# A change to a kernel

A Trainium2 kernel in Tile for eight cores. Each change is traced through the code before it is run; then its result is given, and at the end why.

## The inputs

From the reference program:

~~~python
kernel_name = 'mk_xattn_ffn_d2_seqx_r8_82fae3'
~~~

The reference program's inputs, by name, type and shape, before any split over the cores:

~~~text
x: bfloat16 [64, 128, 128]
ctx_1024: bfloat16 [64, 120, 128]
L0_xattn_W: bfloat16 [128, 128]
L0_xattn_b: bfloat16 [128]
L0_ffn_gate_w: bfloat16 [128, 8]
L0_ffn_sh_gate: bfloat16 [128, 256]
L0_ffn_sh_up: bfloat16 [128, 256]
L0_ffn_sh_down: bfloat16 [256, 128]
L0_ffn_rt_gate: bfloat16 [8, 128, 256]
L0_ffn_rt_up: bfloat16 [8, 128, 256]
L0_ffn_rt_down: bfloat16 [8, 256, 128]
L1_xattn_Wq: bfloat16 [128, 128]
L1_xattn_bq: bfloat16 [128]
L1_xattn_Wk: bfloat16 [128, 128]
L1_xattn_bk: bfloat16 [128]
L1_xattn_Wv: bfloat16 [128, 128]
L1_xattn_bv: bfloat16 [128]
L1_ffn_W_in: bfloat16 [2040, 128]
L1_ffn_b_in: bfloat16 [2040]
L1_ffn_W_out: bfloat16 [128, 2040]
~~~

## The kernel

This version passes the check below.

~~~python
import numpy as np
from concourse import mybir
from concourse.libnrt import PhysicalAddress, get_dma_mask_from_physical, logical_to_physical_core_id
N_GROUPS = 2
GT = 4
M = 120
BIG = 2.0**30
def input_shard_spec():
    s = (("core_a", "core_b", "hbm"), None, None)
    return {"x": s, "ctx_1024": s}
def _tree_tables():
    inner = np.zeros((128, 128), np.float32)
    leaf = np.zeros((128, 128), np.float32)
    for n in range(255):
        col = inner[:, n] if n < 127 else leaf[:, n - 127]
        k, rights = n, 0
        while k:
            up, right = (k - 1) // 2, (k - 1) % 2
            col[up] = BIG if right else -BIG
            rights += right
            k = up
        col[127] = -BIG * rights
    return inner, leaf
def kernel(tc, ins, outs):
    nc = tc.nc
    f32, bf16, fp16 = mybir.dt.float32, mybir.dt.bfloat16, mybir.dt.float16
    Act, Alu, AX = mybir.ActivationFunctionType, mybir.AluOpType, mybir.AxisListType
    out = outs[0]
    V, S, T, G = nc.vector, nc.scalar, nc.tensor, nc.gpsimd
    tree_i, tree_l = _tree_tables()
    sel = np.zeros((128, 8, 128), np.float32)
    for e in range(8):
        sel[e, e, :] = 1.0
    np_bf, np_h = mybir.dt.np(bf16), mybir.dt.np(fp16)
    eye = np.eye(128, dtype=np.float32)
    ident_dram = nc.inline_tensor(eye.astype(np_bf), name="ident")
    identh_dram = nc.inline_tensor(eye.astype(np_h), name="identh")
    tri_dram = nc.inline_tensor(np.concatenate([tree_i, tree_l], axis=1).astype(np_bf), name="tri")
    sel_dram = nc.inline_tensor(sel.reshape(128, 1024).astype(np_bf), name="sel")
    rank8 = np.tile(8.0 - np.arange(8, dtype=np.float32), (128, 4, 1))
    rank_dram = nc.inline_tensor(rank8.reshape(128, 32), name="rank8")
    import contextlib
    with contextlib.ExitStack() as stack:
        wp = stack.enter_context(tc.sbuf_pool(name="weights", bufs=1))
        sp = stack.enter_context(tc.sbuf_pool(name="work", bufs=2))
        pp = stack.enter_context(tc.psum_pool(name="psum", bufs=4))
        ps = stack.enter_context(tc.psum_pool(name="psum_small", bufs=2))
        pa = stack.enter_context(tc.psum_pool(name="psum_acc", bufs=2))
        xin = [wp.tile([128, GT, 128], bf16, name=f"xin{g}") for g in range(2)]
        ctx = [wp.tile([M, GT, 132], bf16, name=f"ctx{g}") for g in range(2)]
        ident = wp.tile([128, 128], bf16, name="ident")
        idh = wp.tile([128, 128], fp16, name="idh")
        w0 = wp.tile([128, 128], bf16, name="w0")
        vecs = wp.tile([128, 3], bf16, name="vecs")
        wqkv = wp.tile([128, 3, 128], bf16, name="wqkv")
        bv4 = wp.tile([1, 512], bf16, name="bv4")
        gw = wp.tile([128, 8], bf16, name="gw")
        sel_t = wp.tile([128, 1024], bf16, name="sel_t")
        tri = wp.tile([128, 256], bf16, name="tri")
        rank = wp.tile([128, 4, 8], f32, name="rank")
        shg = wp.tile([128, 256], bf16, name="shg")
        shu = wp.tile([128, 256], bf16, name="shu")
        shd = wp.tile([128, 2, 128], bf16, name="shd")
        rtg = wp.tile([128, 8, 256], bf16, name="rtg")
        rtu = wp.tile([128, 8, 256], bf16, name="rtu")
        rtd = wp.tile([128, 16, 128], bf16, name="rtd")
        win_i = wp.tile([128, 8, 128], bf16, name="win_i")
        win_l = wp.tile([128, 8, 128], bf16, name="win_l")
        wout = wp.tile([128, 2040], bf16, name="wout")
        bin8 = wp.tile([128, 256], bf16, name="bin8")
        G.memset(bin8[:], 0.0)
        def load(q, dst, src):
            q.dma_start(out=dst, in_=src)
        def load_x(q, g):
            src = ins["x"][4 * g : 4 * g + 4].rearrange("(q c) (k s) h -> (c k) q (s h)", c=2, s=2)
            load(q, xin[g][:].rearrange("p (q s) h -> p q (s h)", s=2), src)
        def load_ctx(q, g):
            load(q, ctx[g][:, :, 0:128], ins["ctx_1024"][4 * g : 4 * g + 4].rearrange("b m h -> m b h"))
        Q = nc.sync
        load_x(Q, 0)
        load_ctx(S, 0)
        load(Q, ident[:], ident_dram[:, :])
        load(S, w0[:], ins["L0_xattn_W"][:, :])
        load(Q, idh[:], identh_dram[:, :])
        load(Q, vecs[:, 0:1], ins["L0_xattn_b"].rearrange("(h o) -> h o", o=1))
        load_x(Q, 1)
        load_ctx(Q, 1)
        load(Q, gw[:], ins["L0_ffn_gate_w"][:, :])
        load(Q, rank[:], rank_dram[:, :].rearrange("p (a b) -> p a b", a=4))
        load(Q, sel_t[:], sel_dram[:, :])
        load(Q, shg[:], ins["L0_ffn_sh_gate"][:, :])
        load(Q, shu[:], ins["L0_ffn_sh_up"][:, :])
        load(Q, rtg[:], ins["L0_ffn_rt_gate"].rearrange("e h i -> h e i"))
        load(Q, rtu[:], ins["L0_ffn_rt_up"].rearrange("e h i -> h e i"))
        load(Q, shd[:], ins["L0_ffn_sh_down"].rearrange("(c i) h -> i c h", c=2))
        load(Q, rtd[:], ins["L0_ffn_rt_down"].rearrange("e (c i) h -> i (e c) h", c=2))
        for i, k in enumerate(("L1_xattn_bq", "L1_xattn_bk")):
            load(Q, vecs[:, i + 1 : i + 2], ins[k].rearrange("(h o) -> h o", o=1))
        for i, k in enumerate(("L1_xattn_Wq", "L1_xattn_Wk", "L1_xattn_Wv")):
            load(Q, wqkv[:, i, :], ins[k][:, :])
        bv_src = ins["L1_xattn_bv"].rearrange("(o h) -> o h", o=1).unsqueeze(1).broadcast_to([1, 4, 128])
        load(Q, bv4[:].rearrange("p (a b) -> p a b", a=4), bv_src)
        wv = ins["L1_ffn_W_in"].rearrange("(p n) d -> n p d", p=8)
        load(Q, win_i[0:127], wv[0:127])
        load(Q, win_l[:], wv[127:255])
        load(Q, wout[:], ins["L1_ffn_W_out"][:, :])
        load(Q, bin8[0:8, 0:255], ins["L1_ffn_b_in"].rearrange("(p n) -> p n", p=8))
        load(Q, tri[:], tri_dram[:, :])
        tri_i = tri[:, 0:128]
        tri_l = tri[:, 128:256]
        mhalf = wp.tile([128, GT], f32, name="mhalf")
        G.memset(mhalf[:], -0.5)
        for g in range(2):
            G.memset(ctx[g][:, :, 128:129], 1.0)
        def psum(pool, dt=f32, n=512):
            return pool.tile([128, n], dt, name="ps" if pool is ps else "pb")
        ctxT = [wp.tile([128, 4 * M], bf16, name=f"ctxT{g}") for g in range(2)]
        cwT = [wp.tile([128, 4 * M], fp16, name=f"cwT{g}") for g in range(2)]
        b0rep = wp.tile([128, 128], bf16, name="b0rep")
        bqrep = wp.tile([128, 128], fp16, name="bqrep")
        bk32 = wp.tile([128, 1], f32, name="bk32")
        wqT = wp.tile([128, 128], bf16, name="wqT")
        kpT = [wp.tile([128, 4 * M], fp16, name=f"kpT{g}") for g in range(2)]
        mT = [wp.tile([128, 4 * M], fp16, name=f"mT{g}") for g in range(2)]
        vp = [wp.tile([M, 4, 132], fp16, name=f"vp{g}") for g in range(2)]
        hots = [wp.tile([128, GT, 128], bf16, name=f"hot{g}") for g in range(2)]
        pTs = [wp.tile([M, 2, 320], fp16, name=f"pT{i}") for i in range(4)]
        for i in range(4):
            G.memset(pTs[i][:], 0.0)
        for g in range(2):
            G.memset(vp[g][:, :, 128:129], 1.0)
            G.memset(hots[g][:], 0.0)
        def prep_l0(g, pool):
            t = psum(pool, bf16, 1024)
            for b in range(4):
                T.transpose(t[:, b * M : (b + 1) * M], ctx[g][:, b, 0:128], ident[0:M, 0:M])
            S.copy(out=ctxT[g][:], in_=t[:, 0 : 4 * M])
            if g == 0:
                V.tensor_copy(out=b0rep[:], in_=vecs[:, 0:1].broadcast_to([128, 128]))
            t = psum(pool)
            T.matmul(t[:, 0 : 4 * M], w0[:], ctxT[g][:], start=True, stop=True)
            S.copy(out=cwT[g][:], in_=t[:, 0 : 4 * M])
        scale = float(1.0 / np.sqrt(np.float32(128.0)))
        ones = wp.tile([1, M], bf16, name="ones")
        G.memset(ones[:], 1.0)
        def prep_l1(g, pool):
            if g == 0:
                V.tensor_copy(out=bqrep[:], in_=vecs[:, 1:2].broadcast_to([128, 128]))
                V.tensor_scalar(out=bk32[:], in0=vecs[:, 2:3], scalar1=scale, scalar2=None, op0=Alu.mult)
                t = psum(pool, bf16, 1024)
                T.transpose(t[:, 0:128], wqkv[:, 0, :], ident[:])
                S.copy(out=wqT[:], in_=t[:, 0:128])
            t = psum(pool)
            T.matmul(t[:, 0 : 4 * M], wqkv[:, 1, :], ctxT[g][:], start=True, stop=True)
            S.activation(out=kpT[g][:], in_=t[:, 0 : 4 * M], func=Act.Identity, bias=bk32[:], scale=scale)
            t = psum(pool)
            T.matmul(t[:, 0 : 4 * M], wqT[:], kpT[g][:], start=True, stop=True)
            S.copy(out=mT[g][:], in_=t[:, 0 : 4 * M])
            t = psum(pool)
            T.matmul(t[0:M, :], ones[:], bv4[:], start=True, stop=False, skip_group_check=True)
            for j in range(4):
                T.matmul(
                    t[0:M, j * 128 : j * 128 + 128], ctxT[g][:, j * M : (j + 1) * M], wqkv[:, 2, :],
                    start=False, stop=True, skip_group_check=True,
                )
            S.copy(out=vp[g][:, :, 0:128], in_=t[0:M, :].rearrange("p (a b) -> p a b", a=4))
        wiT = wp.tile([128, 8, 128], bf16, name="wiT")
        wlT = wp.tile([128, 8, 128], bf16, name="wlT")
        woTi = wp.tile([128, 8, 128], bf16, name="woTi")
        woTl = wp.tile([128, 8, 128], bf16, name="woTl")
        G.memset(wiT[:, :, 127:128], 0.0)
        G.memset(woTi[:], 0.0)
        thr = wp.tile([128, 8], f32, name="thr")
        bin_i = wp.tile([128, 8], f32, name="bin_i")
        bin_l = wp.tile([128, 8], f32, name="bin_l")
        G.memset(thr[:], -1.0)
        G.memset(bin_i[:], 0.0)
        def prep_tree(pool):
            t = psum(pool, bf16, 1024)
            for p in range(8):
                T.transpose(t[:, p * 128 : p * 128 + 127], win_i[0:127, p, :], ident[0:127, 0:127])
            S.copy(out=wiT[:, :, 0:127], in_=t[:].rearrange("p (a b) -> p a b", a=8)[:, :, 0:127])
            t = psum(pool, bf16, 1024)
            for p in range(8):
                T.transpose(t[:, p * 128 : p * 128 + 128], win_l[:, p, :], ident[:])
            S.copy(out=wlT[:].rearrange("p a b -> p (a b)"), in_=t[:])
            t = psum(pool, bf16, 1024)
            for p in range(8):
                T.transpose(t[0:127, p * 128 : p * 128 + 128], wout[:, p * 255 : p * 255 + 127], ident[:])
            S.copy(out=woTi[0:127].rearrange("p a b -> p (a b)"), in_=t[0:127])
            t = psum(pool, bf16, 1024)
            for p in range(8):
                T.transpose(t[:, p * 128 : p * 128 + 128], wout[:, p * 255 + 127 : p * 255 + 255], ident[:])
            S.copy(out=woTl[:].rearrange("p a b -> p (a b)"), in_=t[:])
            t = psum(pool, bf16, 1024)
            T.transpose(t[0:127, 0:128], bin8[:, 0:127], ident[:])
            T.transpose(t[:, 128:256], bin8[:, 127:255], ident[:])
            V.tensor_scalar(out=thr[0:127], in0=t[0:127, 0:8], scalar1=-1.0, scalar2=None, op0=Alu.mult)
            V.tensor_copy(out=bin_i[0:127], in_=t[0:127, 0:8])
            V.tensor_copy(out=bin_l[:], in_=t[:, 128:136])
        group = [0]
        def tile(shape, dt, name):
            big = name in ("mk", "xe", "x1", "x2", "x3", "hotT", "xs", "xsT")
            return sp.tile(shape, dt, name=f"{name}_{group[0]}", bufs=1 if big else 6 if name == "ae" else 2)
        def layernorm(src, xn):
            st = tile([128, 2, 6], f32, "st")
            mv = tile([128, 2, 2], f32, "mv")
            for j in range(2):
                V.bn_stats(out=st[:, j, :], in_=src[j])
            for j in range(2):
                V.bn_aggr(out=mv[:, j, :], in_=st[:, j, :])
            rs = tile([128, 2], f32, "rs")
            ve = tile([128, 2], f32, "ve")
            V.tensor_scalar_add(out=ve[:], in0=mv[:, :, 1], scalar1=1e-5)
            G.tensor_tensor(out=rs[:], in0=ve[:], in1=mhalf[:, 0:2], op=Alu.pow)
            for j in range(2):
                V.tensor_scalar(
                    out=xn[j], in0=src[j], scalar1=mv[:, j, 0:1], scalar2=rs[:, j : j + 1],
                    op0=Alu.subtract, op1=Alu.mult,
                )
        def transposed(xn, xT, pool):
            t = psum(pool, fp16, 256)
            for j in range(2):
                T.transpose(t[:, j * 128 : j * 128 + 128], xn[j], idh[:])
            S.copy(out=xT, in_=t[:])
        def pair(t, q):
            return [t[:, 2 * q + j, :] for j in range(2)]
        def normed_T(g, x, pool):
            group[0] = g
            xn = tile([128, GT, 128], fp16, "xn")
            xT = tile([128, 512], fp16, "xT")
            for q in range(2):
                layernorm(pair(x, q), pair(xn, q))
                transposed(pair(xn, q), xT[:, 256 * q : 256 * q + 256], pool)
            return xn, xT
        def att_pair(g, q, src, keyT, biasT, repl, vals, res, pool):
            group[0] = g
            xn = tile([128, 2, 128], fp16, "axn")
            layernorm(src, [xn[:, j, :] for j in range(2)])
            yield
            group[0] = g
            t = psum(pool, fp16, 256)
            tv = t[:].rearrange("p (c s k) -> p c s k", c=2, s=2)
            for s in range(2):
                T.transpose(tv[:, :, s, :], xn[:, s, :], idh[:])
            xT = tile([128, 256], fp16, "axT")
            S.copy(out=xT[:], in_=t[:])
            yield
            group[0] = g
            sc = psum(pool, f32, 256)
            for c in range(2):
                o = sc[:, c * 128 : c * 128 + M]
                m = slice((2 * q + c) * M, (2 * q + c + 1) * M)
                T.matmul(o, xT[:, c * 128 : c * 128 + 128], keyT[g][:, m], start=True, stop=False)
                T.matmul(o, repl[:], biasT[g][:, m], start=False, stop=True)
            sc3 = sc[:].rearrange("p (a b) -> p a b", a=2)
            mx = tile([128, 2], f32, "mx")
            V.tensor_reduce(out=mx[:], in_=sc3[:, :, 0:M], axis=AX.X, op=Alu.max, negate=True)
            pr = tile([128, 2, 128], fp16, "pr")
            for c in range(2):
                S.activation(out=pr[:, c, 0:M], in_=sc3[:, c, 0:M], func=Act.Exp, bias=mx[:, c : c + 1])
            yield
            group[0] = g
            t = psum(pool, fp16, 256)
            for c in range(2):
                T.transpose(t[0:M, c * 128 : c * 128 + 128], pr[:, c, 0:M], idh[:])
            pT = pTs[2 * g + q]
            S.copy(
                out=pT[:, :, 0:256].rearrange("p c (s n) -> p c s n", s=2)[:, :, :, 0:64],
                in_=t[0:M, :].rearrange("p (c s k) -> p c s k", c=2, s=2),
            )
            pTf = pT[:].rearrange("p c n -> p (c n)")
            yield
            group[0] = g
            o = psum(pool)
            for s in range(2):
                for c in range(2):
                    T.matmul(
                        o[:, s * 256 : s * 256 + 129], pTf[:, c * 256 + s * 128 : c * 256 + s * 128 + 128],
                        vals[g][:, 2 * q + c, 0:129], start=c == 0, stop=c == 1,
                    )
            o3 = o[:].rearrange("p (a b) -> p a b", a=2)
            ri = tile([128, 2], f32, "ri")
            V.reciprocal(out=ri[:], in_=o3[:, :, 128])
            for s in range(2):
                V.scalar_tensor_tensor(
                    out=res[:, 2 * q + s, :], in0=o3[:, s, 0:128], scalar=ri[:, s : s + 1], in1=src[s],
                    op0=Alu.mult, op1=Alu.add,
                )
            yield
        def attention(g, x, keyT, biasT, repl, vals, name, pool):
            group[0] = g
            res = tile([128, GT, 128], f32, name)
            pairs = [att_pair(g, q, pair(x, q), keyT, biasT, repl, vals, res, pool) for q in range(2)]
            for _ in zip(*pairs):
                pass
            return res
        def glu(gp, up, name):
            th = tile([128, 512], fp16, "th")
            S.activation(out=th[:], in_=gp[:], func=Act.Tanh, scale=0.5)
            a = tile([128, 512], f32, "ga")
            V.scalar_tensor_tensor(out=a[:], in0=th[:], scalar=1.0, in1=gp[:], op0=Alu.add, op1=Alu.mult)
            r = tile([128, 512], bf16, name)
            V.scalar_tensor_tensor(out=r[:], in0=a[:], scalar=0.5, in1=up[:], op0=Alu.mult, op1=Alu.mult)
            return r
        def moe_head(g, x, pool):
            xn, xT = normed_T(g, x, pool)
            lg = psum(pool)
            for j in range(GT):
                T.matmul(lg[:, 8 * j : 8 * j + 8], xT[:, j * 128 : j * 128 + 128], gw[:], start=True, stop=True)
            l3 = lg[:, 0:32].rearrange("p (a b) -> p a b", a=GT)
            top = tile([128, GT], f32, "top")
            V.tensor_reduce(out=top[:], in_=l3, axis=AX.X, op=Alu.max)
            eq = tile([128, GT, 8], f32, "eq")
            V.tensor_tensor(out=eq[:], in0=l3, in1=top[:].unsqueeze(2).broadcast_to([128, GT, 8]), op=Alu.is_ge)
            V.tensor_tensor(out=eq[:], in0=eq[:], in1=rank[:], op=Alu.mult)
            first = tile([128, GT], f32, "first")
            V.tensor_reduce(out=first[:], in_=eq[:], axis=AX.X, op=Alu.max)
            hot = hots[g]
            V.tensor_tensor(out=hot[:, :, 0:8], in0=eq[:], in1=first[:].unsqueeze(2).broadcast_to([128, GT, 8]), op=Alu.is_equal)
            sg = tile([128, GT], f32, "sg")
            S.activation(out=sg[:], in_=top[:], func=Act.Tanh, scale=0.5)
            V.tensor_scalar(out=sg[:], in0=sg[:], scalar1=0.5, scalar2=0.5, op0=Alu.mult, op1=Alu.add)
            xs = tile([128, GT, 128], fp16, "xs")
            for j in range(GT):
                V.tensor_scalar(out=xs[:, j, :], in0=xn[:, j, :], scalar1=sg[:, j : j + 1], scalar2=None, op0=Alu.mult)
            t = psum(pool, bf16, 1024)
            for j in range(GT):
                T.transpose(t[:, j * 128 : j * 128 + 128], hot[:, j, :], ident[:])
            hotT = tile([128, 512], bf16, "hotT")
            S.copy(out=hotT[:], in_=t[:, 0:512])
            xsT = tile([128, 512], fp16, "xsT")
            for q in range(2):
                transposed(pair(xs, q), xsT[:, 256 * q : 256 * q + 256], pool)
            return xT, xsT, hotT
        def moe_body(g, x, heads):
            group[0] = g
            xT, xsT, hotT = heads
            mk = tile([128, 8, 512], bf16, "mk")
            xe = tile([128, 8, 512], fp16, "xe")
            acc = pa.tile([128, 512], f32, name="acc")
            def down(a, w, first, last):
                for j in range(GT):
                    T.matmul(
                        acc[:, j * 128 : j * 128 + 128], a[:, j * 128 : j * 128 + 128], w,
                        start=first and j == 0, stop=last, skip_group_check=True,
                    )
            acts = []
            for c in range(2):
                gp, up = psum(pp), psum(pp)
                cs = slice(128 * c, 128 * c + 128)
                T.matmul(gp[:], shg[:, cs], xT[:], start=True, stop=True)
                T.matmul(up[:], shu[:, cs], xT[:], start=True, stop=True)
                acts.append(glu(gp, up, "act"))
            for e in range(8):
                t = psum(pp)
                T.matmul(t[:], sel_t[:, e * 128 : e * 128 + 128], hotT[:], start=True, stop=True)
                S.copy(out=mk[:, e, :], in_=t[:])
                (G if e % 4 == 3 else V).tensor_tensor(out=xe[:, e, :], in0=xsT[:], in1=mk[:, e, :], op=Alu.mult)
            for c in range(2):
                down(acts[c], shd[:, c, :], c == 0, False)
            yield
            group[0] = g
            for c in range(2):
                gp, up = psum(pp), psum(pp)
                cs = slice(128 * c, 128 * c + 128)
                for e in range(8):
                    T.matmul(gp[:], rtg[:, e, cs], xe[:, e, :], start=e == 0, stop=e == 7)
                for e in range(8):
                    T.matmul(up[:], rtu[:, e, cs], xe[:, e, :], start=e == 0, stop=e == 7)
                a = glu(gp, up, "act")
                for e in range(8):
                    ae = tile([128, 512], bf16, "ae")
                    (G if e % 4 == 3 else V).tensor_tensor(out=ae[:], in0=a[:], in1=mk[:, e, :], op=Alu.mult)
                    down(ae, rtd[:, 2 * e + c, :], False, c == 1 and e == 7)
            res = tile([128, GT, 128], f32, "x2")
            V.tensor_tensor(out=res[:].rearrange("p a b -> p (a b)"), in0=acc[:], in1=x[:].rearrange("p a b -> p (a b)"), op=Alu.add)
            x2[g] = res
            yield
        def tree(g, x, xT, dst):
            group[0] = g
            acc = pa.tile([128, 512], f32, name="acc")
            for p in range(8):
                pool = ps if p % 3 == 2 else pp
                li, ll = psum(pool), psum(pool)
                T.matmul(li[:], wiT[:, p, :], xT[:], start=True, stop=False, skip_group_check=True)
                T.matmul(ll[:], wlT[:, p, :], xT[:], start=True, stop=False)
                dec = tile([128, 512], bf16, "dec")
                V.tensor_scalar(out=dec[:], in0=li[:], scalar1=thr[:, p : p + 1], scalar2=None, op0=Alu.is_gt)
                T.matmul(li[:], tri_i, dec[:], start=False, stop=True, skip_group_check=True)
                T.matmul(ll[:], tri_l, dec[:], start=False, stop=True)
                ai = tile([128, 512], bf16, "ai")
                al = tile([128, 512], bf16, "al")
                S.activation(out=ai[:], in_=li[:], func=Act.Silu, bias=bin_i[:, p : p + 1])
                S.activation(out=al[:], in_=ll[:], func=Act.Silu, bias=bin_l[:, p : p + 1])
                for q, (a, w) in enumerate(((ai, woTi), (al, woTl))):
                    for j in range(GT):
                        T.matmul(
                            acc[:, j * 128 : j * 128 + 128], a[:, j * 128 : j * 128 + 128], w[:, p, :],
                            start=p == 0 and q == 0 and j == 0, stop=p == 7 and q == 1, skip_group_check=True,
                        )
            V.tensor_tensor(out=dst.rearrange("p a b -> p (a b)"), in0=acc[:], in1=x[:].rearrange("p a b -> p (a b)"), op=Alu.add)
        mine = [wp.tile([128, 4, 128], bf16, name=f"mine{g}") for g in range(2)]
        every = [wp.tile([128, 8, 512], bf16, name=f"every{g}") for g in range(2)]
        ov = out.rearrange("(r g q c) (k s) h -> g r (c k) q (s h)", r=8, g=2, q=2, s=2)
        def to_rank0(cc, g):
            ET = mybir.EngineType
            for arm in tc.SwitchCoreId([ET.Pool, ET.SP], n=256):
                rank = arm.logical % 8
                base = arm.logical - rank
                phys = [logical_to_physical_core_id(base + r, arm.node_id_4, trn_type="TRN2") for r in range(8)]
                masks = [get_dma_mask_from_physical(phys[r], phys[0]) for r in range(8)]
                if rank == 0:
                    nc.sync.dma_start(out=ov[g, 0], in_=mine[g][:].rearrange("p (q s) h -> p q (s h)", q=2))
                    cc.wait_entry_barrier(synchronizes=[every[g][:]])
                    cc.wait_inc(cc.sems[g], sum(m.bit_count() for m in masks[1:]), acquire=[every[g][:]])
                    for r in range(1, 8):
                        nc.sync.dma_start(out=ov[g, r], in_=every[g][:, r, :].rearrange("p (q n) -> p q n", q=2))
                else:
                    pa = PhysicalAddress.from_phys(phys[0], node_id=arm.node_id_4)
                    cc.remote_dma(
                        every[g][:, rank, :], mine[g][:].rearrange("p b h -> p (b h)"), remote_sem=cc.sems[g],
                        pid=pa.pnc, routing_id=pa.rid, dma_engine_mask=masks[rank],
                    )
        def att0(g, pool):
            return attention(g, xin[g], cwT, ctxT, b0rep, ctx, "x1", pool)
        def att1(g, x, pool):
            return attention(g, x, mT, kpT, bqrep, vp, "x3", pool)
        x2 = [None] * 2
        prep_l0(0, pp)
        x1 = [att0(0, pp)]
        prep_l0(1, ps)
        x1.append(att0(1, ps))
        body0 = moe_body(0, x1[0], moe_head(0, x1[0], pp))
        next(body0)
        body1 = moe_body(1, x1[1], moe_head(1, x1[1], ps))
        next(body0)
        prep_l1(0, ps)
        prep_l1(1, ps)
        prep_tree(ps)
        x3 = [att1(0, x2[0], ps)]
        next(body1)
        next(body1)
        xT = [normed_T(0, x3[0], ps)[1]]
        x3.append(att1(1, x2[1], ps))
        with tc.collective(replica_groups=[list(range(8))], shared_outs=[e[:] for e in every], sems=2) as cc:
            for g in range(2):
                if g == 1:
                    xT.append(normed_T(1, x3[1], ps)[1])
                tree(g, x3[g], xT[g], mine[g][:])
                to_rank0(cc, g)
~~~

## The check

Each version is built for the chip and then run in the instruction-level simulator with its race detector on. The run must end, and the outputs must be finite and agree with the reference within bounds. A version can fail by a data race, a semaphore race, a deadlock, NaN or inf, wrong values, a read of memory that it has not written, or a refusal by the build. The simulator fills memory that was never written with NaN and refuses most reads of bytes that still belong to an earlier tile. Tile gives a tile its slot at its first write; tiles of one tag take their slots in the order in which the code first writes them, while other ready work may be reordered; a deadlock over slots is found when the kernel is built.

## Change 1, to the kernel above

~~~diff
--- before.py
+++ after.py
@@ -68,7 +68,6 @@
         win_l = wp.tile([128, 8, 128], bf16, name="win_l")
         wout = wp.tile([128, 2040], bf16, name="wout")
         bin8 = wp.tile([128, 256], bf16, name="bin8")
-        G.memset(bin8[:], 0.0)
         def load(q, dst, src):
             q.dma_start(out=dst, in_=src)
         def load_x(q, g):
@@ -104,7 +103,6 @@
         load(Q, win_i[0:127], wv[0:127])
         load(Q, win_l[:], wv[127:255])
         load(Q, wout[:], ins["L1_ffn_W_out"][:, :])
-        load(Q, bin8[0:8, 0:255], ins["L1_ffn_b_in"].rearrange("(p n) -> p n", p=8))
         load(Q, tri[:], tri_dram[:, :])
         tri_i = tri[:, 0:128]
         tri_l = tri[:, 128:256]
@@ -112,6 +110,16 @@
         G.memset(mhalf[:], -0.5)
         for g in range(2):
             G.memset(ctx[g][:, :, 128:129], 1.0)
+        marks = {}
+        def mark(name, ins):
+            marks[name] = ins.ins
+            return ins
+        def after(ins, name):
+            tc.add_manual_dep(
+                ins.ins, marks[name].name,
+                mybir.DependencyInfo(mybir.DependencyClass.NoSync, mybir.DependencyReason.DATA), reason=name,
+            )
+            return ins
         def psum(pool, dt=f32, n=512):
             return pool.tile([128, n], dt, name="ps" if pool is ps else "pb")
         ctxT = [wp.tile([128, 4 * M], bf16, name=f"ctxT{g}") for g in range(2)]
@@ -125,15 +133,26 @@
         vp = [wp.tile([M, 4, 132], fp16, name=f"vp{g}") for g in range(2)]
         hots = [wp.tile([128, GT, 128], bf16, name=f"hot{g}") for g in range(2)]
         pTs = [wp.tile([M, 2, 320], fp16, name=f"pT{i}") for i in range(4)]
-        for i in range(4):
+        for i in range(2):
             G.memset(pTs[i][:], 0.0)
-        for g in range(2):
-            G.memset(vp[g][:, :, 128:129], 1.0)
-            G.memset(hots[g][:], 0.0)
+        def late_memsets():
+            for i in range(2, 4):
+                after(G.memset(pTs[i][:], 0.0), "pow01")
+            for g in range(2):
+                after(G.memset(hots[g][:], 0.0), "pow01")
+                after(G.memset(vp[g][:, :, 128:129], 1.0), "pow01")
+            after(G.memset(bin8[:], 0.0), "pow01")
+            load(Q, bin8[0:8, 0:255], ins["L1_ffn_b_in"].rearrange("(p n) -> p n", p=8))
+            after(G.memset(woTi[:], 0.0), "pow01")
+            after(G.memset(wiT[:, :, 127:128], 0.0), "pow01")
+            after(G.memset(thr[:], -1.0), "pow01")
+            after(G.memset(bin_i[:], 0.0), "pow01")
         def prep_l0(g, pool):
             t = psum(pool, bf16, 1024)
             for b in range(4):
-                T.transpose(t[:, b * M : (b + 1) * M], ctx[g][:, b, 0:128], ident[0:M, 0:M])
+                i = T.transpose(t[:, b * M : (b + 1) * M], ctx[g][:, b, 0:128], ident[0:M, 0:M])
+                if g == 1:
+                    after(i, "sc01")
             S.copy(out=ctxT[g][:], in_=t[:, 0 : 4 * M])
             if g == 0:
                 V.tensor_copy(out=b0rep[:], in_=vecs[:, 0:1].broadcast_to([128, 128]))
@@ -168,13 +187,9 @@
         wlT = wp.tile([128, 8, 128], bf16, name="wlT")
         woTi = wp.tile([128, 8, 128], bf16, name="woTi")
         woTl = wp.tile([128, 8, 128], bf16, name="woTl")
-        G.memset(wiT[:, :, 127:128], 0.0)
-        G.memset(woTi[:], 0.0)
         thr = wp.tile([128, 8], f32, name="thr")
         bin_i = wp.tile([128, 8], f32, name="bin_i")
         bin_l = wp.tile([128, 8], f32, name="bin_l")
-        G.memset(thr[:], -1.0)
-        G.memset(bin_i[:], 0.0)
         def prep_tree(pool):
             t = psum(pool, bf16, 1024)
             for p in range(8):
@@ -202,22 +217,26 @@
         def tile(shape, dt, name):
             big = name in ("mk", "xe", "x1", "x2", "x3", "hotT", "xs", "xsT")
             return sp.tile(shape, dt, name=f"{name}_{group[0]}", bufs=1 if big else 6 if name == "ae" else 2)
-        def layernorm(src, xn):
+        def layernorm(src, xn, key=None, behind=None):
             st = tile([128, 2, 6], f32, "st")
             mv = tile([128, 2, 2], f32, "mv")
             for j in range(2):
-                V.bn_stats(out=st[:, j, :], in_=src[j])
+                i = V.bn_stats(out=st[:, j, :], in_=src[j])
+                if behind:
+                    after(i, behind)
             for j in range(2):
                 V.bn_aggr(out=mv[:, j, :], in_=st[:, j, :])
             rs = tile([128, 2], f32, "rs")
             ve = tile([128, 2], f32, "ve")
             V.tensor_scalar_add(out=ve[:], in0=mv[:, :, 1], scalar1=1e-5)
-            G.tensor_tensor(out=rs[:], in0=ve[:], in1=mhalf[:, 0:2], op=Alu.pow)
+            i = G.tensor_tensor(out=rs[:], in0=ve[:], in1=mhalf[:, 0:2], op=Alu.pow)
+            mark("pow" + str(key), i)
             for j in range(2):
-                V.tensor_scalar(
+                i = V.tensor_scalar(
                     out=xn[j], in0=src[j], scalar1=mv[:, j, 0:1], scalar2=rs[:, j : j + 1],
                     op0=Alu.subtract, op1=Alu.mult,
                 )
+                mark("xn" + str(key), i)
         def transposed(xn, xT, pool):
             t = psum(pool, fp16, 256)
             for j in range(2):
@@ -233,10 +252,10 @@
                 layernorm(pair(x, q), pair(xn, q))
                 transposed(pair(xn, q), xT[:, 256 * q : 256 * q + 256], pool)
             return xn, xT
-        def att_pair(g, q, src, keyT, biasT, repl, vals, res, pool):
+        def att_pair(g, q, src, keyT, biasT, repl, vals, res, pool, first):
             group[0] = g
             xn = tile([128, 2, 128], fp16, "axn")
-            layernorm(src, [xn[:, j, :] for j in range(2)])
+            layernorm(src, [xn[:, j, :] for j in range(2)], f"{g}{q}" if first else None, "xn01" if first and g == 1 else None)
             yield
             group[0] = g
             t = psum(pool, fp16, 256)
@@ -252,7 +271,8 @@
                 o = sc[:, c * 128 : c * 128 + M]
                 m = slice((2 * q + c) * M, (2 * q + c + 1) * M)
                 T.matmul(o, xT[:, c * 128 : c * 128 + 128], keyT[g][:, m], start=True, stop=False)
-                T.matmul(o, repl[:], biasT[g][:, m], start=False, stop=True)
+                i = T.matmul(o, repl[:], biasT[g][:, m], start=False, stop=True)
+                mark(f"sc{g}{q}", i)
             sc3 = sc[:].rearrange("p (a b) -> p a b", a=2)
             mx = tile([128, 2], f32, "mx")
             V.tensor_reduce(out=mx[:], in_=sc3[:, :, 0:M], axis=AX.X, op=Alu.max, negate=True)
@@ -291,7 +311,7 @@
         def attention(g, x, keyT, biasT, repl, vals, name, pool):
             group[0] = g
             res = tile([128, GT, 128], f32, name)
-            pairs = [att_pair(g, q, pair(x, q), keyT, biasT, repl, vals, res, pool) for q in range(2)]
+            pairs = [att_pair(g, q, pair(x, q), keyT, biasT, repl, vals, res, pool, name == "x1") for q in range(2)]
             for _ in zip(*pairs):
                 pass
             return res
@@ -429,9 +449,11 @@
         x2 = [None] * 2
         prep_l0(0, pp)
         x1 = [att0(0, pp)]
+        late_memsets()
+        head0 = moe_head(0, x1[0], pp)
         prep_l0(1, ps)
         x1.append(att0(1, ps))
-        body0 = moe_body(0, x1[0], moe_head(0, x1[0], pp))
+        body0 = moe_body(0, x1[0], head0)
         next(body0)
         body1 = moe_body(1, x1[1], moe_head(1, x1[1], ps))
         next(body0)
~~~

### Trace

1. The diff in order.
 - Weights: the early `G.memset(bin8[:], 0.0)` and the early bin8 load go.
 - Helpers: `marks`, `mark` and `after` are added; `after` adds NoSync edges.
 - Constants: only `pTs[0]` and `pTs[1]` are cleared early. `late_memsets` clears `pTs[2..3]`, `hots`, vp column 128, `bin8` (plus its load), `woTi`, wiT column 127, `thr` and `bin_i`.
 - `prep_l0`: the g=1 transposes get an edge to "sc01".
 - The old memsets of wiT, woTi, thr and bin_i go.
 - `layernorm`: gains `key` and `behind`; marks pow and xn.
 - `att_pair` and `attention`: gain `first`; mark sc.
 - Driver: `late_memsets()` and `head0` now come before `prep_l0(1, ps)`.

2. Are the names bound when used? `late_memsets` is defined before `wiT`, `woTi`, `thr` and `bin_i` exist, but it is called in the driver after all four are assigned, and Python resolves closures at the call. Its `ins["L1_ffn_b_in"]` is the kernel's argument: the parameter called `ins` shadows it only inside `mark` and `after`. The new local `i` in `prep_l0`, `layernorm` and `att_pair` collides with nothing read later there. `first` in `att_pair` is separate from the `first` tile in `moe_head`.

3. Do the marks exist at each `after`?
 - `attention(0, ..., "x1")` makes pairs q=0 and q=1 with `first` true, so `layernorm` gets keys "00" and "01". This leaves pow00, xn00, pow01 and xn01. `mark` for sc runs in the third stage and leaves sc00 and sc01.
 - The generators must reach that stage. `for _ in zip(*pairs)` advances both generators together, and each has five yields; on the sixth round pair 0 ends and zip stops. All stages of both pairs have run.
 - Then `late_memsets` finds pow01, `prep_l0(1)` finds sc01, and the g=1 `layernorm` finds xn01. For g=0 `behind` is None.
 - In `att1`, name is "x3", so key None writes "powNone" and "xnNone". `sc01` is overwritten later, but its only user is already traced. No KeyError.

4. Which way does the edge run, and does it need a semaphore? `add_manual_dep(ins.ins, marks[name].name, ...)` gives the later instruction first and the earlier one by name, with a NoSync class. Could the missing wait be a hazard? Each pair is on one engine:
 - Memsets after pow01: `G.memset` behind `G.tensor_tensor`, both Pool.
 - Transposes after sc01: both TensorE.
 - bn_stats after xn01: both VectorE.
 No data passes along these edges: pow01 writes `rs`, sc01 writes a `pb` bank, xn01 writes `axn_0`. The memsets, transposes and bn_stats touch none of those bytes. So only issue order is asked for, and true data dependencies keep their own tracking.

5. Is there a cycle? pow01 depends on `ve` and `mhalf`, whose memset stays early. xn01 depends on pow01. sc01 depends on the g=0 transposes, `cwT[0]`, `ctxT[0]` and `b0rep`. None of these needs anything from group 1 or a late memset. `pTs[1]`, used by g=0 q=1, is still cleared early, since `range(2)` covers 0 and 1. Every edge points back in program order, so the edges alone close no loop.

6. Does each moved clear come before its first use in traced order?
 - `hots[0]`: memset in `late_memsets`, then `V.tensor_tensor(out=hot[:, :, 0:8], ...)` in `head0`, which comes after. The transpose of `hot[:, j, :]` reads all 128 columns; columns 8 to 127 come from the memset. `hots[1]` is used later still.
 - `pTs[2]`, `pTs[3]`: index 2*g+q with g=1, first touched in `att0(1)`, after the call. The copy writes columns 0..63 and 128..191 of each 320-column row; the matmuls read the rest as zeros.
 - vp: the memset covers column 128; `prep_l1` fills 0..127; `att1` reads 0:129. All after the call.
 - `bin8`: the memset writes all, then the load writes rows 0..7, columns 0..254. This overlap is traced in that order, so the DMA waits for Pool. `prep_tree` reads later.
 - `woTi`, wiT column 127, `thr`, `bin_i`: the copies and vector ops that overwrite rows 0..126 are in `prep_tree`, after the call. Partition 127 of thr keeps -1 and of bin_i keeps 0.
 Memory Tile tracks by access history therefore gets the same producers before the same readers.

7. Does the moved bin8 load block the sync queue? It is traced after all the other weight loads, so it sits behind them. It waits for a Pool memset behind pow01, which needs only xin[0]. Nothing earlier needs bin8, and the remaining SP DMAs are the output ones.

8. Does moving `head0` upset slot order? PSUM totals are unchanged: pp 4, ps 2, pa 2, eight banks.
 - Order of "pb" first writes: prep_l0(0), att0(0), head0, body0. Before the change, prep_l0(1) and att0(1) stood between att0(0) and head0, but both use ps, so the "pb" order is identical.
 - Order of "ps": prep_l0(1), att0(1), then moe_head(1). Also identical.
 - Within head0: two transposes, lg, the hot transpose, two more transposes. Each is freed by an S.copy or by V reads that need no later pb tile.
 Could edges block ps? The first ps tile waits for sc01, which uses pb, and att0(0) runs without ps. The two pools do not wait on each other here.

9. SBUF tags: are the names right? `normed_T` sets `group[0] = 0` for head0, so xn_0, xT_0, top_0 and the rest follow att0(0)'s st_0, mv_0, rs_0 and ve_0. att0(1) sets group 1 at each stage. `moe_body` sets 0 again at its start, before mk_0. Group 0 tags are still written in the old relative order, because the moved block in between was all group 1. `xT_0` has two slots; head0 takes one and the next comes only with the tree's normed_T, after body0. hotT_0, xs_0 and xsT_0 have one slot and one use each.

10. Does head0 read late inputs? It needs `gw`, `rank`, `idh` and `ident`, all loaded earlier in the text, and `x1[0]`. `next(body0)` still follows `att0(1)`, and `moe_body` takes the tuple `head0`, which matches `heads`.

11. Operand legality: no new kind of instruction appears. The memsets are Pool writes to SBUF, which the Trainium skill's PSUM page does not bar; none touches PSUM. The helper needs engine calls to return an object with `.ins`; the printed lines do not show that class, so it rests unproved but plain.

12. Weighing: no fault followed to an end. The riskiest new access is the bin8 load over a memset delayed behind pow01; it closes on `after(G.memset(bin8[:], 0.0), "pow01")` standing directly before `load(Q, bin8[0:8, 0:255], ...)`, a tracked overlap. The remaining doubt is the builder's handling of manual edges combined with two ps slots. The forecast is that the version passes.

Verdict before the run: it passes the check (chance of passing: 88 in 100).

### Result

The version passed the check.

## Why change 1 passed

A near version produced NaN or inf:

~~~text
concourse.bass_interp.WorkerFailure: Worker process crashed during simulation: 1 (exit code 1), 2 (exit code 1), 3 (exit code 1), 4 (exit code 1), 5 (exit code 1), 6 (exit code 1), 7 (exit code 1), 8 (exit code 1)
Worker 1 raised bass_rust.NonfiniteError: pb_347 has 61440 nan elements, 93.75%
(The other workers' errors are in this exception's `raised`, and on stderr.)
~~~

From that version to this one:

~~~diff
--- before.py
+++ after.py
@@ -450,6 +450,6 @@
         prep_l0(0, pp)
         x1 = [att0(0, pp)]
+        late_memsets()
         head0 = moe_head(0, x1[0], pp)
-        late_memsets()
         prep_l0(1, ps)
         x1.append(att0(1, ps))
~~~

The easiest place to break was `late_memsets()` against `head0`. `moe_head` writes only `hot[:, :, 0:8]` of `hots[0]`, yet `T.transpose(..., hot[:, j, :], ident[:])` reads all 128 columns. Columns 8 to 127 have one source, `after(G.memset(hots[g][:], 0.0), "pow01")`. Because the call stands before `head0 = moe_head(0, x1[0], pp)`, the memset is traced first, and Tile, which tracks dependencies from the access history, makes the transposes wait for it.

The near version swaps just those two lines. A memset traced after its reader can be ordered only behind that reader. The 120 columns are then still unwritten when the transposes read them, and the simulator supplies NaN. After the transposes they become 120 of 128 partitions: 120 × 512 = 61440, and 120/128 = 93.75%, exactly the message's figures. The tile is likely the `pb` tile of the four hot transposes, since no instruction is named.

The other delayed clears also stand before their first readers: `pTs[2..3]` before `att0(1, ps)`, `hots[1]` before `moe_head(1, x1[1], ps)`, `vp` before `att1`, the rest before `prep_tree` and `tree`. Each manual edge only orders two instructions of one engine; the data waits come from Tile's tracking of access order.

On a chip. No chip run of this version is shown, and a pass in the simulator leaves that open.

The trace in hindsight. The forecast was right; step 6 decided it, in its `hots[0]` line, though step 12 ranked bin8 as riskier.
Step 6, "the matmuls read the rest as zeros": flat columns 512..639 of `pTf` are never read; the last slice ends at 511. Step 6, "overwrite rows 0..126": for wiT the copy fills columns 0..126 on all 128 partitions. Step 7, "needs only xin[0]": pow01 also reads `mhalf`, as step 5 states. Step 1, "`att_pair` and `attention`: gain `first`": only `att_pair` gains it and marks sc; `attention` keeps its parameters and passes `name == "x1"`.
Step 11's `.ins` doubt and step 12's doubt about manual edges with two ps slots are settled by the pass: it built and ran.

To carry over. When clears are gathered into a function and called later, check for each buffer that the call stands in the text before the first instruction reading bytes that only the clear writes, here columns 8 to 127 of `hots[0]`. A tracked dependency makes a reader wait only for writes traced before it.
